# A change to a kernel

A Trainium2 kernel in Tile. Each change is traced through the code before it is run; then its result is given, and at the end why.

## The inputs

From the reference program:

~~~python
kernel_name = 'mk_recurrent_d2_jaxref_r8_8e7c6c'
~~~

The reference program's inputs, by name, type and shape:

~~~text
L0_attn_x: float32 [1, 2048, 128]
L0_attn_Wq: float32 [128, 128]
L0_attn_bq: float32 [128]
L0_attn_Wk: float32 [128, 128]
L0_attn_bk: float32 [128]
L0_attn_Wv: float32 [128, 128]
L0_attn_bv: float32 [128]
L0_ffn_Wqkv: float32 [384, 128]
L0_ffn_bqkv: float32 [384]
L0_ffn_Wo: float32 [128, 128]
L0_ffn_bo: float32 [128]
L0_ffn_g1: float32 [128]
L0_ffn_be1: float32 [128]
L0_ffn_g2: float32 [128]
L0_ffn_be2: float32 [128]
L0_ffn_Wg: float32 [8, 128]
L0_ffn_W1: float32 [8, 128, 512]
L0_ffn_b1: float32 [8, 512]
L0_ffn_W2: float32 [8, 512, 128]
L0_ffn_b2: float32 [8, 128]
L1_attn_W_qkv: float32 [128, 384]
L1_attn_W_out: float32 [128, 128]
L1_ffn_g1: float32 [128]
L1_ffn_g2: float32 [128]
L1_ffn_Wq: float32 [128, 128]
L1_ffn_Wkc: float32 [32, 128]
L1_ffn_Wvc: float32 [32, 128]
L1_ffn_Wo: float32 [128, 128]
L1_ffn_Wr: float32 [8, 128]
L1_ffn_expert_bias: float32 [8]
L1_ffn_sW1: float32 [128, 128]
L1_ffn_sW2: float32 [128, 128]
L1_ffn_sW3: float32 [128, 128]
L1_ffn_eW1: float32 [8, 128, 128]
L1_ffn_eW2: float32 [8, 128, 128]
L1_ffn_eW3: float32 [8, 128, 128]
~~~

## The kernel

This version passes the check below. Parts that the changes do not touch are left out, as marked.

~~~python
import math
from contextlib import ExitStack
import numpy as np
import concourse.bass as bass
import concourse.tile as tile
from concourse import mybir
from concourse.masks import make_identity
from concourse._compat import with_exitstack
F32 = mybir.dt.float32
F32R = mybir.dt.float32r
I32 = mybir.dt.int32
U8 = mybir.dt.uint8
AF = mybir.ActivationFunctionType
ALU = mybir.AluOpType
AX = mybir.AxisListType
PSUM = bass.MemoryType.PSUM
P = 128
T = 2048
NT = T // P
G = 4
NG = NT // G
GW = G * P
E = 8
FC = 4
H0 = 4
DK = P // H0
H1 = 16
HD = P // H1
CS = 64
NC = T // CS
GC = GW // CS
KR = 3 * DK + 2
NS = NT + E - 1
SLOTS = NS * P
WROW = 2 * FC * P + FC + P
WAHEAD = 3
NEG = -1.0e38
PACKS = {
# ... lines 39 to 45 left out
ROWS = [("bo", P), ("g1", P), ("be1", P), ("g2", P), ("be2", P), ("bv", P)]
@with_exitstack
def two_layers(ctx: ExitStack, tc: tile.TileContext, a: dict, out: bass.AP):
    nc = tc.nc
    consts = ctx.enter_context(tc.tile_pool(name="consts", bufs=1))
    weights = ctx.enter_context(tc.tile_pool(name="weights", bufs=1))
    keep = ctx.enter_context(tc.tile_pool(name="keep", bufs=1))
    small = ctx.enter_context(tc.tile_pool(name="small", bufs=4))
    dram = ctx.enter_context(tc.tile_pool(name="dram", bufs=1, space=bass.MemoryType.DRAM))
    ps_av = ctx.enter_context(tc.tile_pool(name="ps_av", bufs=1, space=PSUM))
    ps_ck = ctx.enter_context(tc.tile_pool(name="ps_ck", bufs=6, space=PSUM))
    xs = keep.tile([P, NT, P], F32, tag="xs", name="xs")
    x_in = a["x"].rearrange("(n p) d -> p n d", p=P)
    def load_x(g):
        sl = slice(g * G, (g + 1) * G)
        nc.sync.dma_start(xs[:, sl, :], x_in[:, sl, :])
    c0s, l0s = ExitStack(), ExitStack()
    c0 = c0s.enter_context(tc.tile_pool(name="c0", bufs=1))
    l0 = l0s.enter_context(tc.tile_pool(name="l0", bufs=1, side="right"))
    def pack(name, eng, pool):
        parts = PACKS[name]
        t = pool.tile([P, sum(w for _, w in parts)], F32, tag=name, name=name)
        eng.dma_start(t, a[name])
        lo = 0
        out = {}
        for part, w in parts:
            out[part] = t[:, lo : lo + w]
            lo += w
        return out
# ... lines 75 to 77 left out
    rows_t = c0.tile([P, sum(w for _, w in ROWS)], F32, tag="rows", name="rows")
    nc.scalar.dma_start(rows_t, a["rows"].partition_broadcast(P))
    rows, lo = {}, 0
# ... lines 81 to 86 left out
    ident = consts.tile([P, P], F32, tag="ident", name="ident")
    make_identity(nc, ident)
    causal = consts.tile([P, P], F32, tag="causal", name="causal")
# ... lines 90 to 94 left out
    before_t = consts.tile([P, P], F32, tag="before_t", name="before_t")
# ... lines 96 to 100 left out
    ones_t = consts.tile([P, P], F32, tag="ones_t", name="ones_t")
    nc.vector.memset(ones_t, 1.0)
    rev = consts.tile([P, E], F32, tag="rev", name="rev")
    for e in range(E):
        nc.gpsimd.memset(rev[:, e : e + 1], float(E - e))
    part_i = consts.tile([P, 1], I32, tag="part_i", name="part_i")
    part_f = consts.tile([P, 1], F32, tag="part_f", name="part_f")
    nc.gpsimd.iota(part_i, pattern=[[0, 1]], base=0, channel_multiplier=1)
    nc.vector.tensor_copy(part_f, part_i)
    first_i = consts.tile([P, NS], I32, tag="first_i", name="first_i")
    first_f = consts.tile([P, NS], F32, tag="first_f", name="first_f")
    nc.gpsimd.iota(first_i, pattern=[[P, NS]], base=0, channel_multiplier=0)
    nc.vector.tensor_copy(first_f, first_i)
    def evac(i, dst, src):
        if i % 2 == 0:
            nc.vector.tensor_copy(dst, src)
        else:
            nc.scalar.copy(dst, src)
    def moments(src, tiles, name):
        mv = small.tile([P, len(tiles), 2], F32, tag="mv", name=f"mv_{name}", bufs=6)
        for i, n in enumerate(tiles):
            st = small.tile([P, 6], F32, tag="st", name=f"st_{name}_{n}")
            nc.vector.bn_stats(st, src[:, n, :P])
            nc.vector.bn_aggr(mv[:, i, :], st)
        return mv
    def rsqrt(ve, name):
        shape = [P, ve.shape[1]]
        vh = small.tile(shape, F32, tag="rs_vh", name=f"vh_{name}")
        t = small.tile(shape, F32, tag="rs_t", name=f"t_{name}")
        r = small.tile(shape, F32, tag="rs_r", name=f"r_{name}", bufs=6)
# ... lines 131 to 134 left out
        for _ in range(3):
# ... lines 136 to 139 left out
    def factors(src, tiles, eps, name):
        mv = moments(src, tiles, name)
        ve = small.tile([P, len(tiles)], F32, tag="rs_ve", name=f"ve_{name}")
        nc.vector.tensor_scalar(ve, mv[:, :, 1], eps, None, ALU.add)
        r = rsqrt(ve, name)
        mr = small.tile([P, len(tiles)], F32, tag="mr", name=f"mr_{name}", bufs=6)
        nc.vector.scalar_tensor_tensor(mr, mv[:, :, 0], -1.0, r, ALU.mult, ALU.mult)
        return r, mr
    def scale_shift(dst, src, r, mr):
        nc.gpsimd.tensor_scalar(dst, src, r, mr, ALU.mult, ALU.add)
    def bank(name, pool=None, tag="ck"):
        return (pool or ps_ck).tile([P, GW], F32, tag=tag, name=name)
    def scale_shift_by(i, dst, src, r, mr):
        if i % 2 == 0:
            scale_shift(dst, src, r, mr)
        else:
            nc.scalar.activation(dst, src, AF.Identity, bias=mr, scale=r)
    def by_tile(ps):
        return ps.rearrange("p (j d) -> p j d", j=G)
    def transposed(src, g, name):
        tp = bank(f"tp_{name}_{g}")
        for j in range(G):
            nc.tensor.transpose(tp[:, j * P : (j + 1) * P], src[:, g * G + j, :P], ident)
        return tp
    def spread(row, shape=(P, G, P)):
        return row.unsqueeze(1).to_broadcast(list(shape))
    def first_of_largest(v, pool, name, nt=NT):
        mx = pool.tile([P, nt], F32, tag=f"fl_mx{nt}", name=f"flm_{name}", bufs=2)
        oh = pool.tile([P, nt, E], F32, tag=f"fl_oh{nt}", name=f"flo_{name}", bufs=2)
        cm = pool.tile([P, nt], F32, tag=f"fl_cm{nt}", name=f"flc_{name}", bufs=2)
        whole = [P, nt, E]
        nc.vector.tensor_reduce(mx, v, AX.X, ALU.max)
        nc.vector.tensor_tensor(oh, v, mx.unsqueeze(2).to_broadcast(whole), ALU.is_equal)
        nc.vector.tensor_tensor(oh, oh, rev.unsqueeze(1).to_broadcast(whole), ALU.mult)
        nc.vector.tensor_reduce(cm, oh, AX.X, ALU.max)
        nc.vector.tensor_tensor(oh, oh, cm.unsqueeze(2).to_broadcast(whole), ALU.is_equal)
        return mx, oh
    def gate_stream(z, s, g, th):
        sl = slice(g * G, (g + 1) * G)
        nc.scalar.activation(th, z[:, sl, :], AF.Tanh, scale=0.5)
        nc.vector.scalar_tensor_tensor(th, th, 1.0, z[:, sl, :], ALU.add, ALU.mult)
        nc.vector.scalar_tensor_tensor(th, th, 0.5, s[:, sl, :], ALU.mult, ALU.mult)
        nc.gpsimd.tensor_tensor(xs[:, sl, :], xs[:, sl, :], th, ALU.add)
    wf = l0.tile([P, P], F32, tag="wf", name="wf")
    bf = l0.tile([P, P], F32, tag="bf", name="bf")
# ... lines 185 to 192 left out
    bq_s = l0.tile([P, 1], F32, tag="bq_s", name="bq_s")
    nc.vector.tensor_scalar(bq_s, wa0["bq"], 1.0 / math.sqrt(P), None, ALU.mult)
    xn = l0.tile([P, NT, P], F32, tag="xn", name="xn0")
    xnT = l0.tile([P, T], F32, tag="xnT", name="xnT0")
    y = c0.tile([P, NT, P + 1], F32, tag="y", name="y0")
    yT = l0.tile([P, T], F32, tag="yT", name="yT0")
    lg = l0.tile([P, NT, E], F32, tag="lg", name="lg0")
    qT = c0.tile([P, T], F32, tag="qT", name="qT0")
    kT = c0.tile([P, T], F32, tag="kT", name="kT0")
    val = c0.tile([P, NT, P + 1], F32, tag="val", name="val0")
    s0 = c0.tile([P, NT, P], F32, tag="s0", name="s0")
# ... lines 204 to 207 left out
    def f_x(lo, hi):
        tiles = list(range(lo, hi))
        r, mr = factors(xs, tiles, 1e-5, f"x0_{lo}")
        for i, n in enumerate(tiles):
            scale_shift_by(n, xn[:, n, :], xs[:, n, :], r[:, i : i + 1], mr[:, i : i + 1])
# ... lines 213 to 227 left out
    def f_yT(g):
        cols = slice(g * GW, (g + 1) * GW)
        nc.scalar.activation(
            yT[:, cols], transposed(y, g, "y0"), AF.Identity, bias=wg0["be1"], scale=wg0["g1"]
        )
    def f_lg(g):
        ps = bank(f"lg0_{g}")
        for j in range(G):
            n = g * G + j
            nc.tensor.matmul(
                ps[:, j * E : (j + 1) * E], lhsT=yT[:, n * P : (n + 1) * P], rhs=wg0["wgT"],
                start=True, stop=True,
            )
        nc.vector.tensor_copy(
            lg[:, g * G : (g + 1) * G, :], ps[:, : G * E].rearrange("p (j e) -> p j e", j=G)
        )
# ... lines 244 to 265 left out
    sorted_in = dram.tile([SLOTS, P + 1], F32, tag="sorted_in", name="sorted_in")
    moe_d = dram.tile([T + SLOTS, P], F32, tag="moe_d", name="moe_d")
    slots = sorted_in.rearrange("(n p) d -> p n d", p=P)
    for lo, hi in ((0, 12), (12, NS)):
        blank = c0.tile([P, 12, P + 1], F32, tag="probs", name=f"blank{lo}", bufs=2)
# ... lines 271 to 276 left out
    _, sel = first_of_largest(lg, l0, "g0")
# ... lines 278 to 284 left out
    cum = l0.tile([P, E * NT + 1], F32, tag="cum", name="cum")
# ... lines 286 to 291 left out
    room = small.tile([P, E], F32, tag="room", name="room")
# ... lines 293 to 296 left out
    ends = small.tile([P, E], F32, tag="ends", name="ends")
    nc.vector.tensor_tensor_scan(ends, ones_t[:, :E], room, 0.0, ALU.mult, ALU.add)
    shift = small.tile([P, E], F32, tag="shift", name="shift")
    nc.vector.tensor_tensor(shift, ends, room, ALU.subtract)
    nc.vector.tensor_tensor(shift, shift, lo_e, ALU.subtract)
    whole = [P, NT, E]
    place = l0.tile(whole, F32, tag="place", name="place")
# ... lines 304 to 309 left out
    slot = l0.tile([P, NT], I32, tag="slot", name="slot")
    slot_f = small.tile([P, NT], F32, tag="slot_f", name="slot_f")
    nc.vector.tensor_reduce(slot_f, place, AX.X, ALU.add)
    nc.vector.tensor_copy(slot, slot_f)
    def apart(ins, group):
        tc.declare_no_dep(ins.ins, group=group, reason="each writes rows of its own")
        tc.add_to_no_dep_group(group, ins.ins)
# ... lines 317 to 325 left out
    owner = l0.tile([P, NS, E], F32, tag="owner", name="owner")
# ... lines 327 to 330 left out
    owned = small.tile([P, NS], F32, tag="owned", name="owned")
    nc.vector.tensor_reduce(owned, owner, AX.X, ALU.add)
    nc.vector.tensor_scalar(owned, owned, float(E - 1), float(P), ALU.min, ALU.mult)
    wrow = l0.tile([P, NS], I32, tag="wrow", name="wrow")
# ... lines 335 to 337 left out
    def causal_scores(n):
# ... lines 339 to 341 left out
        mx = small.tile([P, NG], F32, tag="mx", name=f"mx{n}")
        pr = c0.tile([P, T], F32, tag="probs", name=f"probs{n}", bufs=2)
        held = []
        for i, (lo, hi) in enumerate(parts):
# ... lines 346 to 355 left out
        if len(parts) > 1:
            neg = small.tile([P, 1], F32, tag="neg", name=f"neg{n}")
            nc.vector.tensor_reduce(neg, mx[:, : len(parts)], AX.X, ALU.max, negate=True)
        for lo, hi, s in held:
            nc.scalar.activation(pr[:, lo:hi], s[:, : hi - lo], AF.Exp, bias=neg)
        return pr
    def causal_close(n, pr):
        nk = n + 1
        po = bank(f"av{n}", ps_av, ("av2", "to2")[n % 2])
        blocks = [list(range(lo, min(lo + G, nk))) for lo in range(0, nk, G)]
        def turn(i):
            tp = bank(f"pt{n}_{i}")
            for j, k in enumerate(blocks[i]):
                nc.tensor.transpose(
                    tp[:, j * P : (j + 1) * P], pr[:, k * P : (k + 1) * P], ident
                )
            pt = c0.tile([P, GW], F32, tag="pt", name=f"pts{n}_{i}", bufs=3)
            w = len(blocks[i]) * P
            evac(1 if n >= NT - 5 else i + 1, pt[:, :w], tp[:, :w])
            return pt
# ... lines 376 to 386 left out
        rec = small.tile([P, 1], F32, tag="rec", name=f"rec{n}")
# ... lines 388 to 391 left out
    def causal_rows():
        before = None
        for n in range(NT):
            pr = causal_scores(n)
            yield
            if before is not None:
                yield from causal_close(*before)
                closed.append(before[0])
            before = (n, pr)
        yield from causal_close(*before)
        closed.append(before[0])
    closed = []
    def turns(gen, n):
        for _ in range(n):
            if next(gen, "end") == "end":
                break
    wts, xts, ids, hts = {}, {}, {}, {}
    def expert_weights(t):
        w = l0.tile([P, WROW], F32, tag="wt", name=f"wt{t}", bufs=WAHEAD + 1)
        nc.gpsimd.indirect_dma_start(
            out=w, out_offset=None, in_=a["f0_experts"],
            in_offset=bass.IndirectOffsetOnAxis(ap=wrow[:, t : t + 1], axis=0),
        )
        wts[t] = w
    def expert_rows(t):
        k = min(G, NS - t)
        xr = l0.tile([P, G, P + 1], F32, tag="xr", name=f"xr{t}", bufs=3)
        nc.sync.dma_start(
            xr[:, :k, :],
            sorted_in[t * P : (t + k) * P, :].rearrange("(n p) d -> p n d", p=P),
        )
        return xr, k
    def expert_turn(t, xr, k):
        tp = bank(f"xt{t}")
        for j in range(k):
            nc.tensor.transpose(tp[:, j * P : (j + 1) * P], xr[:, j, :P], ident)
        xt = l0.tile([P, GW], F32, tag="xt", name=f"xts{t}", bufs=2)
        nc.vector.tensor_scalar(
            xt[:, : k * P], tp[:, : k * P], wg0["g1"], wg0["be1"], ALU.mult, ALU.add
        )
        for j in range(k):
            xts[t + j] = xt[:, j * P : (j + 1) * P]
            ids[t + j] = xr[:, j, P : P + 1].bitcast(I32)
    def expert_first(t):
        w = wts[t]
        ps = bank(f"eh{t}")
        ht = l0.tile([P, FC, P], F32, tag="ht", name=f"ht{t}", bufs=2)
# ... lines 439 to 443 left out
        for f in range(FC):
            bias = w[:, 2 * FC * P + f : 2 * FC * P + f + 1]
            if f % 2 == 0:
                nc.scalar.activation(ht[:, f, :], ps[:, f * P : (f + 1) * P], AF.Relu, bias=bias)
            else:
                nc.vector.tensor_scalar(
                    ht[:, f, :], ps[:, f * P : (f + 1) * P], bias, 0.0, ALU.add, ALU.max
                )
        hts[t] = ht
    def expert_second(t):
# ... lines 454 to 460 left out
        o = l0.tile([P, P], F32, tag="eo", name=f"eos{t}", bufs=4)
        nc.vector.tensor_tensor(o, ps[:, :P], w[:, 2 * FC * P + FC :], ALU.add)
        apart(
            nc.gpsimd.indirect_dma_start(
                out=moe_d[:, :], out_offset=bass.IndirectOffsetOnAxis(ap=ids.pop(t), axis=0),
                in_=o, in_offset=None,
            ),
            "scatter_out",
# ... lines 469 to 472 left out
    rowsx = expert_rows(0)
    turns(ca, 12)
    for t in range(NS + 1):
        if t < NS:
# ... lines 477 to 485 left out
        if t % 2 == 0:
            turns(ca, 1)
    l0s.close()
    moe = c0.tile([P, NT, P], F32, tag="moe", name="moe")
    for g in range(NG):
        sl = slice(g * G, (g + 1) * G)
        nc.vector.tensor_tensor(y[:, sl, :P], y[:, sl, :P], spread(rows["g1"]), ALU.mult)
        nc.vector.tensor_tensor(y[:, sl, :P], y[:, sl, :P], spread(rows["be1"]), ALU.add)
    for g in range(NG):
        nc.sync.dma_start(
            moe[:, g * G : (g + 1) * G, :],
            moe_d[g * GW : (g + 1) * GW, :].rearrange("(n p) d -> p n d", p=P),
        )
    zr = {}
    def z_stats(i):
        for g in (2 * i, 2 * i + 1):
            sl = slice(g * G, (g + 1) * G)
            nc.gpsimd.tensor_tensor(moe[:, sl, :], moe[:, sl, :], y[:, sl, :P], ALU.add)
        tiles = list(range(i * NT // 2, (i + 1) * NT // 2))
        r, mr = factors(moe, tiles, 1e-5, f"z0_{i}")
        for k, n in enumerate(tiles):
            zr[n] = (r[:, k : k + 1], mr[:, k : k + 1])
    def z_group(g):
        sl = slice(g * G, (g + 1) * G)
        for n in range(g * G, (g + 1) * G):
            scale_shift_by(n, moe[:, n, :], moe[:, n, :], *zr.pop(n))
        nc.vector.tensor_tensor(moe[:, sl, :], moe[:, sl, :], spread(rows["g2"]), ALU.mult)
        nc.gpsimd.tensor_tensor(moe[:, sl, :], moe[:, sl, :], spread(rows["be2"]), ALU.add)
        th = c0.tile([P, G, P], F32, tag="th", name=f"th0_{g}", bufs=2)
        gate_stream(moe, s0, g, th)
# ... lines 516 to 518 left out
    f1_g1, f1_g2, f1_wrT = wl1["g1"], wl1["g2"], wl1["wrT"]
    xn = keep.tile([P, NT, P], F32, tag="xn1", name="xn1")
    s1 = keep.tile([P, NT, P], F32, tag="s1", name="s1")
    comb_d = dram.tile([NG, E, GW], F32, tag="comb_d", name="comb_d")
    parts_d = dram.tile([NG, 2, P, GW], F32, tag="parts_d", name="parts_d")
    r1 = ctx.enter_context(tc.tile_pool(name="r1", bufs=1, side="right", reuse_waits="tile"))
    a1s = ExitStack()
    a1 = a1s.enter_context(tc.tile_pool(name="a1", bufs=1, side="right", reuse_waits="tile"))
    def row(name, dtype=F32):
        return r1.tile([P, GW], dtype, tag="row", name=name, bufs=11)
    def flip(dst, src, name, scale=None, i=0):
        tp = bank(f"tp_{name}")
        for j in range(G):
            nc.tensor.transpose(tp[:, j * P : (j + 1) * P], src[:, j, :], ident)
        if scale is not None:
            nc.vector.tensor_scalar(dst, tp, scale, None, ALU.mult)
        else:
            evac(i, dst, tp)
    def onto_tokens(ps, lhs, w, width):
        for j in range(G):
            nc.tensor.matmul(
                ps[:, j * width : (j + 1) * width], lhsT=lhs[:, j * P : (j + 1) * P], rhs=w,
                start=True, stop=True,
            )
        return ps[:, : G * width].rearrange("p (j w) -> p j w", j=G)
    xnT, nx2T, nxT = {}, {}, {}
    qs = {0: r1.tile([KR, H0, GW], F32R, tag="qs0", name="qs0")}
    ks = r1.tile([KR, T], F32R, tag="ks", name="ks")
    nc.gpsimd.memset(ks[3 * DK :, :].bitcast(F32), 1.0)
    val2 = r1.tile([P, NT, DK], F32, tag="val", name="val2")
    ones = ones_t[:, :DK]
    def load_queries(g):
        for i, j in enumerate((0, 0, 1)):
            nc.sync.dma_start(
                qs[g][i * DK : (i + 1) * DK, :, :].bitcast(F32),
                parts_d[g, j].rearrange("(h k) t -> k h t", h=H0),
            )
    xr1 = {}
    def front_stats(gs):
        n = len(gs) * G
        mv = moments(xs, list(range(gs[0] * G, (gs[-1] + 1) * G)), f"x1_{gs[0]}")
        ve = small.tile([P, 2 * n], F32, tag="rs_ve", name=f"ve_x1_{gs[0]}")
        nc.vector.tensor_scalar(ve[:, :n], mv[:, :, 1], 1e-5, None, ALU.add)
        nc.vector.tensor_scalar(ve[:, n:], mv[:, :, 1], 1.0 + 1e-6, 1e-11, ALU.mult, ALU.add)
        r = rsqrt(ve, f"x1_{gs[0]}").rearrange("p (i j) -> p i j", i=2)
        mr = small.tile([P, 2, n], F32, tag="mr8", name=f"mr_x1_{gs[0]}", bufs=2)
        nc.vector.scalar_tensor_tensor(
            mr, mv[:, :, 0].unsqueeze(1).to_broadcast([P, 2, n]), -1.0, r, ALU.mult, ALU.mult
        )
        for k in range(n):
# ... lines 569 to 571 left out
    def front(g):
        cols = slice(g * GW, (g + 1) * GW)
        tiles = slice(g * G, (g + 1) * G)
        nx = row(f"nx_{g}").rearrange("p (j d) -> p j d", j=G)
        for j in range(G):
            scale_shift_by(j, nx[:, j, :], xs[:, g * G + j, :], *xr1[g * G + j][1])
        yield
        nxT = row(f"nxT_{g}")
        flip(nxT, nx, f"nx_{g}", scale=f1_g1)
        ps = bank(f"k2_{g}")
        nc.tensor.matmul(ps[: 3 * DK, :], lhsT=f1_wkc, rhs=nxT, start=True, stop=True)
        nc.scalar.copy(ks[: 3 * DK, cols], ps[: 3 * DK, :])
        low = slice(DK, 2 * DK)
        nc.vector.tensor_tensor(ks[low, cols], ps[low, :], ks[low, cols].bitcast(F32), ALU.subtract)
        yield
        ps = bank(f"q2_{g}")
        nc.tensor.matmul(ps, lhsT=f1_wqT, rhs=nxT, start=True, stop=True)
        scale = 1.0 / math.sqrt(DK)
        qh, ql = row(f"qh_{g}", F32R), row(f"ql_{g}", F32R)
        nc.scalar.mul(qh, ps, scale)
        nc.vector.scalar_tensor_tensor(ql, ps, scale, qh.bitcast(F32), ALU.mult, ALU.subtract)
        for i, t in enumerate((qh, ql)):
            nc.sync.dma_start(parts_d[g, i], t.bitcast(F32))
        if g == 0:
            load_queries(0)
        yield
        nc.scalar.copy(val2[:, tiles, :], onto_tokens(bank(f"v2_{g}"), nxT, f1_wvcT, DK))
        for n in range(g * G, (g + 1) * G):
            scale_shift_by(n, xn[:, n, :], xs[:, n, :], *xr1[n][0])
        xnT[g] = keep.tile([P, GW], F32, tag="xT", name=f"xnT1_{g}", bufs=2 * NG)
        flip(xnT[g], xn[:, tiles, :], f"xn1_{g}", i=1)
        yield
    hmask = a1.tile([P, H1], F32, tag="hmask", name="hmask")
    half = a1.tile([P, H1 // 2], F32, tag="half", name="half")
    sel1 = a1.tile([GC, GW], F32, tag="sel1", name="sel1")
    for m, pattern, cm, w in (
        (hmask, [[-HD, H1]], 1, HD),
        (sel1, [[1, GW]], -CS, CS),
    ):
        nc.gpsimd.memset(m, 1.0)
# ... lines 612 to 618 left out
        )
    nc.gpsimd.tensor_tensor(half, hmask[:, : H1 // 2], hmask[:, H1 // 2 :], ALU.add)
    late_f = a1.tile([P, CS], F32, tag="late_f", name="late_f")
    late = a1.tile([P, CS], U8, tag="late", name="late")
    nc.gpsimd.memset(late_f, 1.0)
    for c in range(2):
        v = late_f[c * CS : (c + 1) * CS, :]
        nc.gpsimd.affine_select(
            out=v, in_=v, compare_op=ALU.is_gt, fill=0.0, base=0,
            pattern=[[1, CS]], channel_multiplier=-1,
        )
    nc.vector.tensor_copy(late, late_f)
    masked = a1.tile([P, 1], F32, tag="masked", name="masked")
    nc.gpsimd.memset(masked, -65000.0)
    vbs = []
    for b in range(2):
        vb = a1.tile([P, GC, H1 // 2, 2, HD + 1], F32, tag=f"vb{b}", name=f"vb{b}")
        nc.gpsimd.memset(vb, 0.0)
        for i in range(2):
            nc.gpsimd.memset(vb[i * CS : (i + 1) * CS, :, :, i, HD : HD + 1], 1.0)
        vbs.append(vb)
    cumk = a1.tile([P, NC + 1], F32, tag="cumk", name="cumk")
    cumv = a1.tile([P, NC + 1], F32, tag="cumv", name="cumv")
    nc.vector.memset(cumk[:, 0:1], 0.0)
    nc.vector.memset(cumv[:, 0:1], 0.0)
    whole = [P, H1 // 2, CS]
    def chunk_group(g):
        c0 = g * GC
        while g not in xnT:
            yield
        qT, kT = row(f"qT1_{g}"), row(f"kT1_{g}")
        ps = bank(f"q1_{g}")
        nc.tensor.matmul(ps, lhsT=wqkv1[:, 0:P], rhs=xnT[g], start=True, stop=True)
        nc.scalar.mul(qT, ps, HD**-0.5)
        yield
        ps = bank(f"k1_{g}")
        nc.tensor.matmul(ps, lhsT=wqkv1[:, P : 2 * P], rhs=xnT[g], start=True, stop=True)
        nc.scalar.copy(kT, ps)
        xsum = small.tile([P, GC], F32, tag="xsum", name=f"xsum{g}", bufs=2)
        nc.vector.tensor_reduce(xsum, xnT[g].rearrange("p (c k) -> p c k", k=CS), AX.X, ALU.add)
        yield
        ps = bank(f"m1_{g}")
        for i in range(2):
            nc.tensor.matmul(
                ps[:, i * GC : (i + 1) * GC], lhsT=wqkv1[:, (i + 1) * P : (i + 2) * P], rhs=xsum,
                start=True, stop=True,
            )
        m = small.tile([P, 2, GC], F32, tag="cm", name=f"cm{g}", bufs=2)
        nc.vector.tensor_scalar(
            m, ps[:, : 2 * GC].rearrange("p (i c) -> p i c", i=2), 1.0 / CS, None, ALU.mult
        )
        for i, cum in enumerate((cumk, cumv)):
            nc.vector.tensor_tensor_scan(
                cum[:, c0 + 1 : c0 + GC + 1], ones_t[:, :GC], m[:, i, :], cum[:, c0 : c0 + 1],
                ALU.mult, ALU.add,
            )
        ck = a1.tile([P, GC, H1], F32, tag="ckm", name=f"ckm{g}", bufs=2)
        nc.vector.tensor_tensor(
            ck, cumk[:, c0 : c0 + GC].unsqueeze(2).to_broadcast([P, GC, H1]),
            hmask.unsqueeze(1).to_broadcast([P, GC, H1]), ALU.mult,
        )
        yield
        vb = vbs[g % 2]
        for b in range(2):
            ps = ps_ck.tile([P, G, H1 // 2, 2, HD], F32, tag="ck", name=f"vv_{g}_{b}")
            for c in range(G):
                t = (b * G + c) * CS
                for i in range(2):
                    nc.tensor.matmul(
                        ps[i * CS : (i + 1) * CS, c], lhsT=xnT[g][:, t : t + CS],
                        rhs=wqkv1[:, 2 * P : 3 * P], start=True, stop=True,
                    )
            for i in range(2):
                half = slice(i * CS, (i + 1) * CS)
                nc.scalar.copy(vb[half, b * G : (b + 1) * G, :, i, 0:HD], ps[half, :, :, i, :])
            yield
        tp = bank(f"tp_cv{g}")
        nc.tensor.transpose(tp[:GC, :P], cumv[:, c0 : c0 + GC], ident)
        cv = a1.tile([GC, P], F32, tag="cv", name=f"cv{g}", bufs=2)
        nc.vector.tensor_scalar(cv, tp[:GC, :P], 0.5, None, ALU.mult)
        yield
        return qT, kT, vb, ck, cv
    def chunk_scores(n, have):
        qT, kT = have[0], have[1]
        prs = []
        ss = [ps_ck.tile(whole, F32, tag="ck", name=f"ls{n}_{b}") for b in range(2)]
        for i in range(2):
            c = (2 * n + i) % GC
            kx = a1.tile(whole, F32, tag="kx", name=f"kx{n}_{i}", bufs=3)
            nc.gpsimd.tensor_tensor(
                kx, kT[:, c * CS : (c + 1) * CS].unsqueeze(1).to_broadcast(whole),
                half.unsqueeze(2).to_broadcast(whole), ALU.mult,
            )
            for b in range(2):
                of = slice(b * P // 2, (b + 1) * P // 2)
                nc.tensor.matmul(
                    ss[b][i * CS : (i + 1) * CS], lhsT=qT[of, c * CS : (c + 1) * CS], rhs=kx[of],
                    start=True, stop=True,
                )
        for b, s in enumerate(ss):
            nc.vector.copy_predicated(
                s, late.unsqueeze(1).to_broadcast(whole), masked.unsqueeze(2).to_broadcast(whole)
            )
            mx = small.tile([P, H1 // 2], F32, tag="lmx", name=f"lmx{n}_{b}")
            nc.vector.tensor_reduce(mx, s, AX.X, ALU.max, negate=True)
            pr = a1.tile(whole, F32, tag="lp", name=f"lp{n}_{b}", bufs=4)
            for h in range(H1 // 2):
                nc.scalar.activation(pr[:, h, :], s[:, h, :], AF.Exp, bias=mx[:, h : h + 1])
            prs.append(pr)
            yield
        return prs
    def chunk_close(n, prs, have):
        qT, _, vb, ck, cv = have
        pts = []
        for b in range(2):
            tp = ps_ck.tile([P, G, P], F32, tag="ck", name=f"ltp{n}_{b}")
            for j in range(G):
                nc.tensor.transpose(tp[:, j, :], prs[b][:, 2 * j : 2 * j + 2, :], ident)
            pt = a1.tile([P, G, P], F32, tag="lpt", name=f"lpt{n}_{b}", bufs=3)
            nc.scalar.copy(pt, tp)
            pts.append(pt)
            yield
        no = H1 * (HD + 1)
        po = bank(f"lo{n}")
        for i in range(2):
            c = (2 * n + i) % GC
            half = slice(i * CS, (i + 1) * CS)
            for hp in range(H1 // 2):
                w = 2 * (HD + 1)
                nc.tensor.matmul(
                    po[half, hp * w : (hp + 1) * w], lhsT=pts[hp // G][:, hp % G, half],
                    rhs=vb[:, c, hp], start=True, stop=True,
                )
            nc.tensor.matmul(
                po[half, no : no + H1], lhsT=qT[:, c * CS : (c + 1) * CS], rhs=ck[:, c, :],
                start=True, stop=True,
            )
        nc.tensor.matmul(
            po[:, no + H1 : no + H1 + P], lhsT=sel1[:, n % G * P : (n % G + 1) * P], rhs=cv,
            start=True, stop=True,
        )
        loc = po[:, :no].rearrange("p (h w) -> p h w", h=H1)
        rec = small.tile([P, H1], F32, tag="lrec", name=f"lrec{n}")
        sg = small.tile([P, H1], F32, tag="lsg", name=f"lsg{n}")
        nc.vector.reciprocal(rec, loc[:, :, HD])
        nc.scalar.activation(sg, po[:, no : no + H1], AF.Tanh, scale=0.5)
        nc.vector.tensor_scalar(sg, sg, 0.5, 0.5, ALU.mult, ALU.add)
        heads = [P, H1, HD]
        o = s1[:, n, :].rearrange("p (h d) -> p h d", h=H1)
        cr = small.tile(heads, F32, tag="lcr", name=f"lcr{n}")
        nc.vector.tensor_tensor(
            o, loc[:, :, 0:HD], rec.unsqueeze(2).to_broadcast(heads), ALU.mult
        )
        nc.vector.tensor_tensor(
            cr, po[:, no + H1 : no + H1 + P].rearrange("p (h d) -> p h d", h=H1),
            sg.unsqueeze(2).to_broadcast(heads), ALU.mult,
        )
        nc.gpsimd.tensor_tensor(o, o, cr, ALU.add)
        yield
    def chunk_out(g):
        tiles = slice(g * G, (g + 1) * G)
        oT1 = row(f"oT1_{g}")
        flip(oT1, s1[:, tiles, :], f"o1_{g}", i=1)
        yield
        nc.scalar.copy(s1[:, tiles, :], onto_tokens(bank(f"s1_{g}"), oT1, wout1, P))
        yield
    def chunked():
        before = None
        for g in range(NG):
            have = yield from chunk_group(g)
            for n in range(g * G, (g + 1) * G):
                prs = yield from chunk_scores(n, have)
                if before is not None:
                    yield from chunk_close(*before)
                    if before[0] % G == G - 1:
                        yield from chunk_out(before[0] // G)
                before = (n, prs, have)
        yield from chunk_close(*before)
        yield from chunk_out(NG - 1)
    def peaks(b):
        mx = small.tile([P, H0, G, NG], F32, tag="mx2", name=f"mx2_{b}", bufs=2)
        for i, h in [(i, h) for i in range(NG) for h in range(H0)]:
            while i not in xnT:
                yield
            for j in range(G):
                q = qs[b][: 3 * DK, h, j * P : (j + 1) * P]
                s = bank(f"pk{b}_{h}_{j}_{i}")
                nc.tensor.matmul(
                    s, lhsT=q, rhs=ks[: 3 * DK, i * GW : (i + 1) * GW], start=True, stop=True
                )
                nc.vector.tensor_reduce(mx[:, h, j, i : i + 1], s, AX.X, ALU.max)
                yield
        neg = small.tile([P, H0, G], F32, tag="neg2", name=f"neg2_{b}", bufs=2)
        nhl = small.tile([P, 2, H0 * G], F32R, tag="nhl", name=f"nhl_{b}", bufs=2)
        nc.vector.tensor_reduce(neg, mx, AX.X, ALU.max, negate=True)
        neg = neg.rearrange("p h j -> p (h j)")
        nc.vector.tensor_copy(nhl[:, 0, :], neg)
        nc.vector.tensor_tensor(nhl[:, 1, :], neg, nhl[:, 0, :].bitcast(F32), ALU.subtract)
        yield
        tp = bank(f"tp_n{b}")
        rows = 2 * H0 * G
        nc.tensor.transpose(
            tp[:rows, :P], nhl.rearrange("p i r -> p (i r)").bitcast(F32), ident
        )
        nt = small.tile([rows, P], F32R, tag="nt", name=f"nt_{b}", bufs=2)
        nc.vector.tensor_copy(nt, tp[:rows, :P])
        nc.sync.dma_start(
            qs[b][3 * DK :, :, :].rearrange("i h (j q) -> i (h j) q", q=P).bitcast(F32),
            nt.bitcast(F32),
        )
    steps = [(b, k) for b in range(NG) for k in range(NT)]
    exs, boths, accs, sums, raw, oTs = {}, {}, {}, {}, {}, {}
    def scores_of(i, h):
        b, k = steps[i]
        if h % 2 == 0:
            exs[i, h // 2] = f1.tile([P, 2, GW], F32, tag="ex", name=f"ex{b}_{k}_{h}", bufs=8)
        s = bank(f"st{b}_{k}_{h}")
        nc.tensor.matmul(
            s, lhsT=ks[:, k * P : (k + 1) * P], rhs=qs[b][:, h, :], start=True, stop=True
        )
        nc.scalar.activation(exs[i, h // 2][:, h % 2, :], s, AF.Exp)
    def values_of(i):
        b, k = steps[i]
        if k == 0:
            accs[b] = bank(f"av2{b}", ps_av, "av2")
        for h in range(H0):
            nc.tensor.matmul(
                accs[b][h * DK : (h + 1) * DK, :], lhsT=val2[:, k, :], rhs=exs[i, h // 2][:, h % 2, :],
                start=k == 0, stop=k == NT - 1,
            )
        if k == NT - 1:
            raw[b] = row(f"oT2_{b}")
            nc.vector.tensor_copy(raw[b], accs.pop(b))
        if k % 2 == 1:
            boths[i] = []
            for h in range(2):
                both = f1.tile([P, 2, GW], F32, tag="both", name=f"both{b}_{k}_{h}", bufs=3)
                nc.gpsimd.tensor_tensor(both, exs.pop((i - 1, h)), exs.pop((i, h)), ALU.add)
                boths[i].append(both)
    def totals_of(i):
        b, k = steps[i]
# ... lines 860 to 867 left out
        if k == NT - 1:
            rec = row(f"rec2_{b}")
            nc.vector.reciprocal(rec, sums.pop(b))
            oTs[b] = raw.pop(b)
            nc.vector.tensor_tensor(oTs[b], oTs[b], rec, ALU.mult)
    def first_two(g, lg):
        each = [P, G, E]
        m0 = small.tile([P, G], F32, tag="m0", name=f"m0_{g}")
        nc.vector.tensor_reduce(m0, lg, AX.X, ALU.max)
        nc.vector.tensor_tensor(lg, lg, m0.unsqueeze(2).to_broadcast(each), ALU.subtract)
        nc.scalar.activation(lg, lg, AF.Exp)
        nc.vector.tensor_reduce(m0, lg, AX.X, ALU.add)
        nc.vector.reciprocal(m0, m0)
        nc.vector.tensor_tensor(lg, lg, m0.unsqueeze(2).to_broadcast(each), ALU.mult)
        p1, oh1 = first_of_largest(lg, small, f"r1_{g}", G)
        nc.vector.scalar_tensor_tensor(lg, oh1, -4.0, lg, ALU.mult, ALU.add)
        p2, oh2 = first_of_largest(lg, small, f"r2_{g}", G)
        e2 = small.tile([P, G], F32, tag="e2", name=f"e2_{g}")
        c1 = small.tile([P, G], F32, tag="c1", name=f"c1_{g}")
        nc.vector.tensor_tensor(e2, p2, p1, ALU.subtract)
        nc.scalar.activation(e2, e2, AF.Exp)
        nc.vector.tensor_scalar(c1, e2, 1.0, None, ALU.add)
        nc.vector.reciprocal(c1, c1)
        nc.vector.tensor_tensor(e2, e2, c1, ALU.mult)
        nc.vector.tensor_tensor(oh1, oh1, c1.unsqueeze(2).to_broadcast(each), ALU.mult)
        nc.vector.tensor_tensor(oh2, oh2, e2.unsqueeze(2).to_broadcast(each), ALU.mult)
        nc.vector.tensor_tensor(oh1, oh1, oh2, ALU.add)
        return oh1
    def route(g):
        sl = slice(g * G, (g + 1) * G)
        ps = onto_tokens(bank(f"ao2_{g}"), oTs.pop(g), f1_woT, P)
        nc.vector.tensor_tensor(xn[:, sl, :], ps, xn[:, sl, :], ALU.add)
        yield
        mv = moments(xn, list(range(g * G, (g + 1) * G)), f"r2_{g}")
        ms = small.tile([P, G], F32, tag="ms", name=f"ms_r2_{g}")
        nc.vector.tensor_tensor(ms, mv[:, :, 0], mv[:, :, 0], ALU.mult)
        nc.vector.tensor_tensor(ms, ms, mv[:, :, 1], ALU.add)
        nc.vector.tensor_scalar(ms, ms, 1e-6, None, ALU.add)
        r = rsqrt(ms, f"r2_{g}")
        nx = row(f"nx2_{g}").rearrange("p (j d) -> p j d", j=G)
        for j in range(G):
            nc.vector.tensor_scalar(
                nx[:, j, :], xn[:, g * G + j, :], r[:, j : j + 1], None, ALU.mult
            )
        yield
        tp = bank(f"tp_nx2_{g}")
        for j in range(G):
            nc.tensor.transpose(tp[:, j * P : (j + 1) * P], nx[:, j, :], ident)
        hi, lo = [
            keep.tile([P, GW], F32R, tag="xT", name=f"nx2T_{g}_{i}", bufs=2 * NG) for i in range(2)
# ... lines 918 to 932 left out
        lg = small.tile([P, G, E], F32, tag="lg1", name=f"lg1s_{g}")
# ... lines 934 to 937 left out
        tp = bank(f"tp_c{g}")
# ... lines 939 to 944 left out
    ck, pk = chunked(), peaks(0)
# ... lines 946 to 954 left out
    for _ in range(5):
# ... lines 956 to 961 left out
    for _ in front(3):
# ... lines 963 to 966 left out
    f1 = ctx.enter_context(tc.tile_pool(name="f1", bufs=1, reuse_waits="tile"))
    for g in range(1, NG):
        qs[g] = f1.tile([KR, H0, GW], F32R, tag=f"qs{g}", name=f"qs{g}")
        load_queries(g)
    for i, _ in enumerate(pk):
# ... lines 972 to 974 left out
    def weights_in():
        t = ctx.enter_context(tc.tile_pool(name="mo", bufs=1, side="right", reuse_waits="tile"))
        mo.append(t)
        w2 = t.tile([P, E + 1, P], F32, tag="w2", name="w2")
        whl = [t.tile([P, E + 1, 2, P], F32R, tag=f"w{i}", name=f"w{i}") for i in range(2)]
        nc.sync.dma_start(w2, a["f1_experts"][:, :, 2, :])
        mo.extend([*whl, w2])
        for lo in range(0, E + 1, 3):
            es = slice(lo, lo + 3)
            w = t.tile([P, 3, 2, P], F32, tag="w", name=f"w_{lo}", bufs=1)
            nc.sync.dma_start(w, a["f1_experts"][:, es, 0:2, :])
# ... lines 986 to 991 left out
    def product(name, e, i, x):
        ps = bank(name)
        for k, (part, of) in enumerate(((0, 0), (1, 0), (0, 1))):
            nc.tensor.matmul(
                ps, lhsT=mo[1 + part][:, e, i, :], rhs=x[of], start=k == 0, stop=k == 2
            )
        return ps
    def experts(g):
        acc = bank(f"eo1_{g}")
        def close(e, h):
            nc.tensor.matmul(acc, lhsT=mo[3][:, e, :], rhs=h, start=e == 0, stop=e == E)
        before = []
        for e in range(E + 1):
            if e > 0:
                c = mo[0].tile([P, GW], F32, tag="cb", name=f"cb{g}_{e}", bufs=3)
                nc.sync.dma_start(c, comb_d[g, e - 1].partition_broadcast(P))
            gate = product(f"g{g}_{e}", e, 0, nx2T[g])
            h = mo[0].tile([P, GW], F32, tag="h1", name=f"h1_{g}_{e}", bufs=4)
            nc.scalar.activation(h, gate, AF.Tanh, scale=0.5)
            nc.vector.scalar_tensor_tensor(h, h, 1.0, gate, ALU.add, ALU.mult)
            yield
# ... lines 1013 to 1015 left out
            else:
                nc.vector.tensor_tensor(h, h, up, ALU.mult)
                nc.gpsimd.tensor_tensor(h, h, c, ALU.mult)
            before.append((e, h))
            yield
            if len(before) > 2:
                close(*before.pop(0))
                yield
        for b in before:
            close(*b)
        sl = slice(g * G, (g + 1) * G)
        m = mo[0].tile([P, GW], F32, tag="h1", name=f"moe1_{g}", bufs=4)
        nc.scalar.copy(m, acc)
        yield
        tp = ps_ck.tile([P, G, P], F32, tag="ck", name=f"tp_moe{g}")
        for j in range(G):
            nc.tensor.transpose(tp[:, j, :], m[:, j * P : (j + 1) * P], ident)
        nc.vector.tensor_tensor(xn[:, sl, :], tp, xn[:, sl, :], ALU.add)
        yield
        th = mo[0].tile([P, G, P], F32, tag="h1", name=f"th_{g}", bufs=4)
        gate_stream(xn, s1, g, th)
        nc.sync.dma_start(out.rearrange("(n p) d -> p n d", p=P)[:, sl, :], xs[:, sl, :])
        yield
    def some_experts():
        yield from weights_in()
        for g in range(NG - 1):
            yield from experts(g)
    ta, ga = iter(()), iter(())
    for i in range(len(steps) + 3):
        if i < len(steps):
            b, k = steps[i]
            if k == 0 and b + 1 < NG:
                pk = peaks(b + 1)
            if k == 4 and b + 1 == NG:
                turns(ck, 1000)
                a1s.close()
                ga = some_experts()
            for h in range(H0):
                scores_of(i, h)
                if h == 1 or h == 3:
                    turns(pk, 2 + (k % 4 == 0))
                    turns(ck, 1 + h // 2)
            if b + 1 == NG:
                turns(ga, 2)
        if 0 <= i - 1 < len(steps):
            values_of(i - 1)
        if 0 <= i - 3 < len(steps) and steps[i - 3][1] % 2 == 1:
            totals_of(i - 3)
            if steps[i - 3][1] == NT - 1:
                ta = route(steps[i - 3][0])
        if i < len(steps):
            turns(ta, 1)
    for _ in ta:
        turns(ga, 5)
    turns(ga, 1000)
    for _ in experts(NG - 1):
        pass
def _layout(d):
    col = lambda b: b.reshape(P, 1)
    f0 = {k[7:]: v for k, v in d.items() if k.startswith("L0_ffn_")}
    f1 = {k[7:]: v for k, v in d.items() if k.startswith("L1_ffn_")}
    a0 = {k[8:]: v for k, v in d.items() if k.startswith("L0_attn_")}
    parts = {
# ... lines 1079 to 1086 left out
        "layer1": {
            "wqkv": d["L1_attn_W_qkv"], "wout": d["L1_attn_W_out"], "wqT": f1["Wq"].T,
            "wkcT": np.concatenate([f1["Wkc"].T] * 3, axis=1), "wvcT": f1["Wvc"].T,
            "woT": f1["Wo"].T, "wrT": f1["Wr"].T, "eb": np.broadcast_to(f1["expert_bias"], (P, E)),
            "g1": col(f1["g1"]), "g2": col(f1["g2"]),
        },
    }
# ... lines 1094 to 1103 left out
    out["f0_experts"] = np.concatenate(
        [
            f0["W1"],
            f0["W2"].reshape(E, FC, P, P).transpose(0, 2, 1, 3).reshape(E, P, FC * P),
            f0["b1"].reshape(E, FC, P).transpose(0, 2, 1),
            np.broadcast_to(f0["b2"][:, None, :], (E, P, P)),
        ],
        axis=2,
    ).reshape(E * P, WROW)
    out["f1_experts"] = np.stack(
        [
            np.concatenate([f1[f"sW{i}"].T[:, None, :], f1[f"eW{i}"].transpose(2, 0, 1)], axis=1)
            for i in (1, 3, 2)
        ],
        axis=2,
    )
    return {name: np.ascontiguousarray(v) for name, v in out.items()}
def kernel(**inputs):
    import concourse.bacc as bacc
    from concourse.bass_utils import run_bass_kernel_spmd
    arrays = _layout({name: np.asarray(v) for name, v in inputs.items()})
    nc = bacc.Bacc("TRN2", target_bir_lowering=False, num_devices=1)
    aps = {
        name: nc.dram_tensor(
            f"in_{name}_dram", v.shape, mybir.dt.from_np(v.dtype), kind="ExternalInput"
        ).ap()
        for name, v in arrays.items()
    }
    out = nc.dram_tensor("out_0_dram", (T, P), F32, kind="ExternalOutput").ap()
    with tile.TileContext(nc, schedule_with_timeline_sim=True) as tc:
        two_layers(tc, aps, out)
    r = run_bass_kernel_spmd(
# ... lines 1136 to 1139 left out
~~~

## The check

Each version is built for the chip and then run in the instruction-level simulator with its race detector on. The run must end, and the outputs must be finite and agree with the reference within bounds. A version can fail by a data race, a semaphore race, a deadlock, NaN or inf, wrong values, a read of memory that it has not written, or a refusal by the build. The simulator fills memory that was never written with NaN and refuses most reads of bytes that still belong to an earlier tile. Tile gives a tile its slot at its first write; tiles of one tag take their slots in the order in which the code first writes them, while other ready work may be reordered; a deadlock over slots is found when the kernel is built. The race detector takes semaphore waits and drains, with what follows from them, as order. Queue order serves between TensorE's matmuls and transposes, except in the row-tile case below; on another engine it does not order a compute instruction's write after an earlier compute instruction's read, whatever the distance. It also counts as data races, when nothing orders them, two engines on one PSUM bank and 32-partition quadrant, reads included; two matmuls from different row tiles of one tiling mode into one bank and quadrant; and two Pool instructions in which different Q7 cores both read or both write the same 16 partitions, the cores being counted from each operand's start partition. A wait on an engine's compute instruction covers its earlier compute instructions. Most reads of SBUF or PSUM bytes last written under another tensor's name are refused, padding included.

## Change 1, to the kernel above

~~~diff
--- before.py
+++ after.py
@@ -525,7 +525,7 @@
     a1s = ExitStack()
     a1 = a1s.enter_context(tc.tile_pool(name="a1", bufs=1, side="right", reuse_waits="tile"))
     def row(name, dtype=F32):
-        return r1.tile([P, GW], dtype, tag="row", name=name, bufs=11)
+        return r1.tile([P, GW], dtype, tag="row", name=name, bufs=9)
     def flip(dst, src, name, scale=None, i=0):
         tp = bank(f"tp_{name}")
         for j in range(G):
@@ -698,80 +698,83 @@
         nc.vector.tensor_scalar(cv, tp[:GC, :P], 0.5, None, ALU.mult)
         yield
         return qT, kT, vb, ck, cv
-    def chunk_scores(n, have):
-        qT, kT = have[0], have[1]
-        prs = []
-        ss = [ps_ck.tile(whole, F32, tag="ck", name=f"ls{n}_{b}") for b in range(2)]
+    def chunk_keys(n, have):
+        kxs = []
         for i in range(2):
             c = (2 * n + i) % GC
             kx = a1.tile(whole, F32, tag="kx", name=f"kx{n}_{i}", bufs=3)
             nc.gpsimd.tensor_tensor(
-                kx, kT[:, c * CS : (c + 1) * CS].unsqueeze(1).to_broadcast(whole),
+                kx, have[1][:, c * CS : (c + 1) * CS].unsqueeze(1).to_broadcast(whole),
                 half.unsqueeze(2).to_broadcast(whole), ALU.mult,
             )
-            for b in range(2):
-                of = slice(b * P // 2, (b + 1) * P // 2)
-                nc.tensor.matmul(
-                    ss[b][i * CS : (i + 1) * CS], lhsT=qT[of, c * CS : (c + 1) * CS], rhs=kx[of],
-                    start=True, stop=True,
-                )
-        for b, s in enumerate(ss):
-            nc.vector.copy_predicated(
-                s, late.unsqueeze(1).to_broadcast(whole), masked.unsqueeze(2).to_broadcast(whole)
-            )
-            mx = small.tile([P, H1 // 2], F32, tag="lmx", name=f"lmx{n}_{b}")
-            nc.vector.tensor_reduce(mx, s, AX.X, ALU.max, negate=True)
-            pr = a1.tile(whole, F32, tag="lp", name=f"lp{n}_{b}", bufs=4)
-            for h in range(H1 // 2):
-                nc.scalar.activation(pr[:, h, :], s[:, h, :], AF.Exp, bias=mx[:, h : h + 1])
-            prs.append(pr)
-            yield
-        return prs
-    def chunk_close(n, prs, have):
-        qT, _, vb, ck, cv = have
-        pts = []
-        for b in range(2):
-            tp = ps_ck.tile([P, G, P], F32, tag="ck", name=f"ltp{n}_{b}")
-            for j in range(G):
-                nc.tensor.transpose(tp[:, j, :], prs[b][:, 2 * j : 2 * j + 2, :], ident)
-            pt = a1.tile([P, G, P], F32, tag="lpt", name=f"lpt{n}_{b}", bufs=3)
-            nc.scalar.copy(pt, tp)
-            pts.append(pt)
-            yield
-        no = H1 * (HD + 1)
-        po = bank(f"lo{n}")
+            kxs.append(kx)
+        return kxs
+    def chunk_scores(n, b, have, kxs):
+        s = ps_ck.tile(whole, F32, tag="ck", name=f"ls{n}_{b}")
+        of = slice(b * P // 2, (b + 1) * P // 2)
         for i in range(2):
             c = (2 * n + i) % GC
-            half = slice(i * CS, (i + 1) * CS)
-            for hp in range(H1 // 2):
-                w = 2 * (HD + 1)
-                nc.tensor.matmul(
-                    po[half, hp * w : (hp + 1) * w], lhsT=pts[hp // G][:, hp % G, half],
-                    rhs=vb[:, c, hp], start=True, stop=True,
-                )
             nc.tensor.matmul(
-                po[half, no : no + H1], lhsT=qT[:, c * CS : (c + 1) * CS], rhs=ck[:, c, :],
-                start=True, stop=True,
-            )
+                s[i * CS : (i + 1) * CS], lhsT=have[0][of, c * CS : (c + 1) * CS],
+                rhs=kxs[i][of], start=True, stop=True,
+            )
+        nc.vector.copy_predicated(
+            s, late.unsqueeze(1).to_broadcast(whole), masked.unsqueeze(2).to_broadcast(whole)
+        )
+        mx = small.tile([P, H1 // 2], F32, tag="lmx", name=f"lmx{n}_{b}")
+        nc.vector.tensor_reduce(mx, s, AX.X, ALU.max, negate=True)
+        return s, mx
+    def chunk_turn(n, b, pr):
+        tp = ps_ck.tile([P, G, P], F32, tag="ck", name=f"ltp{n}_{b}")
+        for j in range(G):
+            nc.tensor.transpose(tp[:, j, :], pr[:, 2 * j : 2 * j + 2, :], ident)
+        pt = a1.tile([P, G, P], F32, tag="lpt", name=f"lpt{n}_{b}", bufs=3)
+        nc.scalar.copy(pt, tp)
+        return pt
+    def chunk_close(n, pts, have):
+        qT, _, vb, ck, cv = have
+        c = 2 * n % GC
+        w = 2 * 2 * (HD + 1)
+        no = w * H1 // 2
+        nq = no + 2 * H1
+        po = bank(f"lo{n}")
+        for hp in range(H1 // 2):
+            nc.tensor.matmul(
+                po[:, hp * w : (hp + 1) * w], lhsT=pts[hp // G][:, hp % G, :],
+                rhs=vb[:, c : c + 2, hp], start=True, stop=True,
+            )
+            if hp == 3:
+                yield
         nc.tensor.matmul(
-            po[:, no + H1 : no + H1 + P], lhsT=sel1[:, n % G * P : (n % G + 1) * P], rhs=cv,
+            po[:, no:nq], lhsT=qT[:, c * CS : (c + 2) * CS], rhs=ck[:, c : c + 2, :],
             start=True, stop=True,
         )
-        loc = po[:, :no].rearrange("p (h w) -> p h w", h=H1)
+        nc.tensor.matmul(
+            po[:, nq : nq + P], lhsT=sel1[:, n % G * P : (n % G + 1) * P], rhs=cv,
+            start=True, stop=True,
+        )
+        yield
         rec = small.tile([P, H1], F32, tag="lrec", name=f"lrec{n}")
         sg = small.tile([P, H1], F32, tag="lsg", name=f"lsg{n}")
-        nc.vector.reciprocal(rec, loc[:, :, HD])
-        nc.scalar.activation(sg, po[:, no : no + H1], AF.Tanh, scale=0.5)
+        o = s1[:, n, :].rearrange("p (h d) -> p h d", h=H1)
+        cr = small.tile([P, H1, HD], F32, tag="lcr", name=f"lcr{n}")
+        for i in range(2):
+            of = slice(i * CS, (i + 1) * CS)
+            pairs = [CS, H1 // 2, 2, HD]
+            loc = po[of, :no].rearrange("p (h i j w) -> p h i j w", h=H1 // 2, i=2, j=2)[:, :, i]
+            r = rec[of].rearrange("p (h j) -> p h j", j=2)
+            nc.vector.reciprocal(r, loc[:, :, :, HD])
+            nc.scalar.activation(
+                sg[of], po[of, no + i * H1 : no + (i + 1) * H1], AF.Tanh, scale=0.5
+            )
+            nc.vector.tensor_tensor(
+                o[of].rearrange("p (h j) d -> p h j d", j=2), loc[:, :, :, 0:HD],
+                r.unsqueeze(3).to_broadcast(pairs), ALU.mult,
+            )
         nc.vector.tensor_scalar(sg, sg, 0.5, 0.5, ALU.mult, ALU.add)
-        heads = [P, H1, HD]
-        o = s1[:, n, :].rearrange("p (h d) -> p h d", h=H1)
-        cr = small.tile(heads, F32, tag="lcr", name=f"lcr{n}")
         nc.vector.tensor_tensor(
-            o, loc[:, :, 0:HD], rec.unsqueeze(2).to_broadcast(heads), ALU.mult
-        )
-        nc.vector.tensor_tensor(
-            cr, po[:, no + H1 : no + H1 + P].rearrange("p (h d) -> p h d", h=H1),
-            sg.unsqueeze(2).to_broadcast(heads), ALU.mult,
+            cr, po[:, nq : nq + P].rearrange("p (h d) -> p h d", h=H1),
+            sg.unsqueeze(2).to_broadcast([P, H1, HD]), ALU.mult,
         )
         nc.gpsimd.tensor_tensor(o, o, cr, ALU.add)
         yield
@@ -786,14 +789,35 @@
         before = None
         for g in range(NG):
             have = yield from chunk_group(g)
+            kxs = chunk_keys(g * G, have)
             for n in range(g * G, (g + 1) * G):
-                prs = yield from chunk_scores(n, have)
+                now, prs, pts = kxs, [], []
+                if n % G + 1 < G:
+                    kxs = chunk_keys(n + 1, have)
+                for b in range(2):
+                    s, mx = chunk_scores(n, b, have, now)
+                    yield
+                    if before is not None:
+                        pts.append(chunk_turn(before[0], b, before[1][b]))
+                        yield
+                    pr = a1.tile(whole, F32, tag="lp", name=f"lp{n}_{b}", bufs=4)
+                    for h in range(H1 // 2):
+                        nc.scalar.activation(
+                            pr[:, h, :], s[:, h, :], AF.Exp, bias=mx[:, h : h + 1]
+                        )
+                        if h % 4 == 3:
+                            yield
+                    prs.append(pr)
                 if before is not None:
-                    yield from chunk_close(*before)
+                    yield from chunk_close(before[0], pts, before[2])
                     if before[0] % G == G - 1:
                         yield from chunk_out(before[0] // G)
                 before = (n, prs, have)
-        yield from chunk_close(*before)
+        pts = []
+        for b in range(2):
+            pts.append(chunk_turn(before[0], b, before[1][b]))
+            yield
+        yield from chunk_close(before[0], pts, before[2])
         yield from chunk_out(NG - 1)
     def peaks(b):
         mx = small.tile([P, H0, G, NG], F32, tag="mx2", name=f"mx2_{b}", bufs=2)
@@ -831,7 +855,7 @@
     def scores_of(i, h):
         b, k = steps[i]
         if h % 2 == 0:
-            exs[i, h // 2] = f1.tile([P, 2, GW], F32, tag="ex", name=f"ex{b}_{k}_{h}", bufs=8)
+            exs[i, h // 2] = f1.tile([P, 2, GW], F32, tag="ex", name=f"ex{b}_{k}_{h}", bufs=7)
         s = bank(f"st{b}_{k}_{h}")
         nc.tensor.matmul(
             s, lhsT=ks[:, k * P : (k + 1) * P], rhs=qs[b][:, h, :], start=True, stop=True
@@ -1052,9 +1076,8 @@
                 ga = some_experts()
             for h in range(H0):
                 scores_of(i, h)
-                if h == 1 or h == 3:
-                    turns(pk, 2 + (k % 4 == 0))
-                    turns(ck, 1 + h // 2)
+                turns(pk, 1 + (h == 3))
+                turns(ck, 1 + (h == 3))
             if b + 1 == NG:
                 turns(ga, 2)
         if 0 <= i - 1 < len(steps):
~~~

### Trace

1. The hunks, in order.
 - `row`: tag "row" in pool r1 goes from 11 to 9 slots of 2 KiB.
 - The `chunk_scores`/`chunk_close` block is split into `chunk_keys` (tag "kx", 3 slots), `chunk_scores(n, b)` (one "ck" bank, "lmx"), `chunk_turn` ("ck" bank, "lpt", 3 slots) and a wider `chunk_close` (bank `lo{n}`, 448 columns).
 - `chunked`: keys are made one tile ahead, with more yields and "lp" (4 slots).
 - `scores_of`: tag "ex" goes from 8 to 7 slots of 4 KiB.
 - Main loop: `turns(pk, …)` and `turns(ck, …)` now run at every h.

2. Column layout of `po`. HD is 128/16 = 8, so `w = 2 * 2 * (HD + 1)` is 36, `no = w * H1 // 2` is 36*16//2 = 288, `nq` is 320, and the end is 448. That is within 512 fp32, one bank. `vb[:, c : c + 2, hp]` is [128, 2, 2, 9], 36 values. `ck[:, c : c + 2, :]` is 32 values. Both match their outputs. `c = 2 * n % GC` runs 0, 2, 4, 6, so c+2 ends at 8 = GC. The widths hold.

3. Do the merged matmuls give the old values? `pt` has rows (head of the pair, key) and 128 token columns. `vb` is zero except where partition half equals the pair index, so column (hp, i, j, w) of a token is its probabilities for head 2hp+j against chunk c+i. A token of half i needs only its own i. The reader takes `"p (h i j w) -> p h i j w"` and then `[:, :, i]` on `po[of, :no]`: 8 heads-pairs by 2 by 9, own chunk only. The products with the other chunk are finite and unread. The gate scores work alike: `po[of, no + i * H1 : no + (i + 1) * H1]`. The `sel1` product has unchanged operands and moves only to columns 320–447.

4. Accumulation flags in `po`. Each of the 10 matmuls has `start=True, stop=True`, and none adds to another. The Trainium skill's PSUM page says first_mm clears bits over the bank and not data, so earlier columns keep their values. The K=8 `sel1` product and the K=128 ones share the bank, but K=8 and K=128 are different tiling modes, not row tiles of one mode. In `chunk_scores` both i use the same partitions `of`, hence one row tile per bank. No conflict appears.

5. New operands. The reciprocal reads PSUM at partitions 0 or 64 and writes `rec[of]` on the same ones. The product has one PSUM input (`loc`), one SBUF input (`r`) and output `o[of]`, each with three free dims: 8, 2, 8. One PSUM tensor input is the limit the PSUM page states. With a single SBUF tensor input the quadrant rule does not arise. Both halves of `rec`, `sg` and `o` are written (i = 0, 1) before `tensor_scalar(sg…)` and the Pool add read all 128 partitions. Vector and scalar alternate on the bank of `po`; it is one tile, so its accesses are tracked and serialised.

6. Names. In `chunk_keys`, `half` is not assigned locally, so it is the a1 mask tile [P, 8]; `chunk_close` no longer shadows it, and `chunk_group` has its own slice. `whole` is the last outer binding, [P, 8, 64]. The order `before[0], pts, before[2]` fits `(n, prs, have)`. Each read has its writer.

7. Question: can "kx" with 3 slots hold the look-ahead? At n=0, `chunk_keys(0)` takes slots 0 and 1. `chunk_keys(1)` takes slot 2 for kx1_0, and kx1_1 finds none free. In code order four tiles are live, one more than the slots. kx1_1 must wait for the release of kx0_0, whose last reader is the matmul of `chunk_scores(0, 1, …)`, coded later. That matmul needs `now` (kx0_0 and kx0_1, already written), qT and a "ck" bank. It does not need kx1_1, which only `chunk_scores(1, …)` reads. The wait goes one way only.

8. Could that wait close through "ck" or Pool? Between b=0 and b=1 other generators write "ck" banks. A score bank drains into an "ex" tile, whose slot may be freed by the Pool add into `both`, coded after kx1_1. That add is ready work without regard to kx1_1, and other ready work may pass a tile waiting for a slot. A middle trip, n=5, is the same: kx6_1 waits on `chunk_scores(5, 1)`. At n%4 == 3 no keys are made, and at the next group all earlier kx tiles have had their reads. No cycle results, although here the code relies on reordering.

9. "lp" and "lpt". Writing lp(n,0) leaves lp(n-1,1) live, with lp(n-1,0) already turned: at most three live of 4. Two lpt tiles are live until `chunk_close`, against 3 slots. "ckm" and "cv" hold two groups, and the g-2 ones are last read during group g-1. All fit.

10. "ck" banks. s is held across yields until its eight exps; `po` is held across two yields. s is drained before `chunk_close` begins, so the chunk stream holds s plus one transient, or `po`. Other streams drain each bank they take, and `acc` of `experts` starts only after `turns(ck, 1000)`. Six suffice.

11. "ex" at 7. At i=2, tiles of steps 0, 1 and 2 are live: 6. `values_of(1)` then issues both adds, releasing four. The peak is 6 on every pair, and the last trips only release.

12. qT of two groups and the newer kT overlap at a group boundary (3), and `oT1` is written only after the last read of the older qT (still 3). A `front` holds at most nxT, qh and ql (3): 6 together. Later `raw` and `rec2`, then `nx2`, replace those three. The hidden parts of `front`, `route` and `totals_of`, and the lines driving the fronts, are left out; no printed line exceeds 9.

13. Turn counts. `peaks` needs 64 + 1 yields and an end, 66 calls; each step now gives 5, so 16 steps give 80. The bias rows of the next `qs` are therefore written before its first score. Chunked has 6 + 4*11 + 2 = 52 yields per group, 208 in all; any remainder at k=4 of the last b is drained by `turns(ck, 1000)` before `a1s.close()`. s1 is complete before `gate_stream` reads it.

14. SBUF shrinks (4 KiB in r1, 4 KiB in f1), and no new tag grows. Weighing it: arithmetic, layout and operands agree, and no unordered access was found. The riskiest new access is the first write of kx(n+1)_1, closed by `chunk_scores(n, b, have, now)` reading only `now`. The forecast is a pass, with a slot deadlock as the remaining doubt.

Verdict before the run: it passes the check (chance of passing: 83 in 100).

### Result

The version passed the check.

## Why change 1 passed

A near version read memory that it had not written, or went out of bounds:

~~~text
RuntimeError: Attempt to read data for sbuf tensor qs1_2488 (id: 405) accessed memory that's potentially conflicting with
  - rows_86 (line 78, id: 8)
~~~

From that version to this one:

~~~diff
--- before.py
+++ after.py
@@ -1077,5 +1077,5 @@
             for h in range(H0):
                 scores_of(i, h)
-                turns(pk, 1)
+                turns(pk, 1 + (h == 3))
                 turns(ck, 1 + (h == 3))
             if b + 1 == NG:
~~~

The place most easily broken is the pacing of `peaks`, in the rewritten `turns` lines. Its loop yields 64 times (4 groups × 4 heads × 4 tiles) and once more after `nhl`. Only the 66th call runs the transpose and the DMA into `qs[b][3 * DK :, :, :]`, rows 96 and 97 of 98. `load_queries` writes only rows 0 to 95, which is all `peaks` itself reads; `scores_of` reads all 98.

`turns(pk, 1 + (h == 3))` gives 5 calls a step, 80 over 16 steps, so that DMA is written at k = 13, before `pk = peaks(b + 1)` drops the generator. The old pacing gave 72.

The near version's `turns(pk, 1)` gives 64. The generator is dropped two calls short, so rows 96 and 97 are never written. The message names `qs1` and not `qs0`: `peaks(0)` is exhausted by its own loop, while `peaks(1)` is the first paced by these lines. The refused read is likely the first score matmul of b = 1, finding bytes of the older tile `rows` under those rows.

The rule comes from the code (a generator's tail runs only if it is called often enough) and from the stated check: most reads of bytes last written under another tensor's name are refused. The near version on a chip: not run.

The trace in hindsight. The forecast was right. No step that the forecast rests on is false; step 12 errs in speaking of hidden parts of `front`, which is printed whole. Step 13 decided it: "64 + 1 yields and an end, 66 calls; each step now gives 5, so 16 steps give 80" recounts exactly, and the near version's 64 calls show how narrow that is. Step 14 placed the greatest risk at the fourth `kx` tile in 3 slots; the near version's message points instead to the turn count that step 13 had closed. The pass settles, for this build, the open slot doubts of steps 7 to 12: `kx` look-ahead, "ck" banks, "ex" at 7 and "row" at 9. Steps 10 and 12 rested partly on left-out lines of `route` and `totals_of` and of the loops that drive the fronts, and step 8 on Tile reordering ready work past a waiting tile.

To carry over. When a change repaces a generator whose writes follow its last yield, count the calls it gets before it is replaced against its yields plus one, and check which rows of the tile only that tail writes.
